# Query LayerNorm as one pass shared between VectorE and ScalarE, with the TensorE start-up order rearranged

A Trainium2 kernel in raw Bass, reviewed for correctness before it was run.

## The reference

~~~python
import numpy as np
import jax
import jax.numpy as jnp
def _softmax(x, axis=-1):
    return jax.nn.softmax(x, axis=axis)
def _gelu(x):
    return jax.nn.gelu(x, approximate=True)
def _silu(x):
    return jax.nn.silu(x)
def _sigmoid(x):
    return jax.nn.sigmoid(x)
def _layernorm(x, axis=-1, eps=1e-05):
    m = jnp.mean(x, axis=axis, keepdims=True)
    v = jnp.var(x, axis=axis, keepdims=True)
    return (x - m) / jnp.sqrt(v + eps)
def _scatter_add(tgt, idx, src, axis=0):
    return tgt.at[idx].add(src)
def _segment_sum(src, seg, n):
    return jax.ops.segment_sum(src, seg, n)
kernel_name = 'mk_flamingo_gated_d1_seqx_r8_90b618'
def setup_inputs(seed: int=0):
    np.random.seed(seed)
    _w = jnp.asarray
    def _rec_inputs():
        import jax
        import jax.numpy as jnp
        _rk = jax.random.key(seed)
        x = 0.0003765 + 1 * jax.random.normal(jax.random.fold_in(_rk, 1), (8, 128, 256), jnp.float32)
        _lenS = 128 - jax.random.randint(jax.random.fold_in(_rk, 7), (8,), 0, max(1, 128 // 4) + 1, jnp.int32)
        _lenS2 = 128 - jax.random.randint(jax.random.fold_in(_rk, 8), (8,), 0, max(1, 128 // 4) + 1, jnp.int32)
        _ctx_2048P = jax.random.normal(jax.random.fold_in(_rk, 11), (8, 16, 256), jnp.float32)
        _ctx_2048c = jax.random.dirichlet(jax.random.fold_in(_rk, 511), 0.3 * jnp.ones((16,), jnp.float32), (8, 128))
        _ctx_2048t = jnp.einsum('bsk,bkd->bsd', _ctx_2048c, _ctx_2048P)
        _ctx_2048t = _ctx_2048t * jax.lax.rsqrt(jnp.mean(jnp.square(_ctx_2048t)) + 1e-12) * 0.953939
        ctx_2048 = -0.000292821 + 1.00034 * (_ctx_2048t + 0.3 * jax.random.normal(jax.random.fold_in(_rk, 611), (8, 128, 256), jnp.float32))
        _g = jax.random.normal(jax.random.fold_in(_rk, 9001), (2, 1), jnp.float32)
        _g = jnp.sign(_g) * jnp.maximum(jnp.abs(_g), 1.0) + (_g == 0) * 1.0
        g_xattn = _g[0]
        g_ffn = _g[1]
        return (x, ctx_2048, g_xattn, g_ffn)
    x, ctx_2048, g_xattn, g_ffn = _rec_inputs()
    def _L0_xattn_setup():
        import jax, jax.numpy as jnp
        import numpy as np
        key = jax.random.key(seed)
        k1, k2, k3, k4, k5 = jax.random.split(key, 5)
        B, D_MODEL, L = (2, 128, 256)
        HEAD_DIM = 8
        H = D_MODEL // HEAD_DIM
        return {'k': jax.random.normal(k1, (B, D_MODEL, L), dtype=jnp.float32), 'v': jax.random.normal(k2, (B, D_MODEL, L), dtype=jnp.float32), 'q': jax.random.normal(k3, (B, D_MODEL, L), dtype=jnp.float32), 'ssm_kernel': jax.random.normal(k4, (H, L), dtype=jnp.float32), 'D': jax.random.normal(k5, (H,), dtype=jnp.float32), 'head_dim': HEAD_DIM}
    _L0_xattn_all = _L0_xattn_setup()
    _L0_xattn_in = {k: v for k, v in _L0_xattn_all.items() if k in ('ssm_kernel', 'D')}
    del _L0_xattn_all
    def _L0_ffn_setup():
        import jax, jax.numpy as jnp
        import numpy as np
        H, I, E = (256, 512, 8)
        B, S = (2, 256)
        key = jax.random.key(seed)
        ks = jax.random.split(key, 5)
        scale = 0.02
        return {'hidden_states': jax.random.normal(ks[0], (B, S, H), dtype=jnp.float32), 'router_w': jax.random.normal(ks[1], (H, E), dtype=jnp.float32) * scale, 'gate_w': jax.random.normal(ks[2], (E, H, I), dtype=jnp.float32) * scale, 'up_w': jax.random.normal(ks[3], (E, H, I), dtype=jnp.float32) * scale, 'down_w': jax.random.normal(ks[4], (E, I, H), dtype=jnp.float32) * scale}
    _L0_ffn_all = _L0_ffn_setup()
    _L0_ffn_in = {k: v for k, v in _L0_ffn_all.items() if k in ('router_w', 'gate_w', 'up_w', 'down_w')}
    del _L0_ffn_all
    return {'x': x, 'ctx_2048': ctx_2048, 'g_xattn': g_xattn, 'g_ffn': g_ffn, 'L0_xattn_ssm_kernel': _L0_xattn_in['ssm_kernel'], 'L0_xattn_D': _L0_xattn_in['D'], 'L0_ffn_router_w': _L0_ffn_in['router_w'], 'L0_ffn_gate_w': _L0_ffn_in['gate_w'], 'L0_ffn_up_w': _L0_ffn_in['up_w'], 'L0_ffn_down_w': _L0_ffn_in['down_w']}
def reference(x, ctx_2048, g_xattn, g_ffn, L0_xattn_ssm_kernel, L0_xattn_D, L0_ffn_router_w, L0_ffn_gate_w, L0_ffn_up_w, L0_ffn_down_w):
    import jax
    import jax.numpy as jnp
    def _L0_xattn_ref(k, v, q, ssm_kernel, D, head_dim):
        import jax, jax.numpy as jnp
        import numpy as np
        B, HD, L = k.shape
        H = HD // head_dim
        fft_size = 2 * L
        k_ = k.reshape(B, H, head_dim, L)
        v_ = v.reshape(B, H, head_dim, L)
        q_ = q.reshape(B, H, head_dim, L)
        kv = jnp.einsum('bhil,bhjl->bijhl', k_, v_)
        kv_f = jnp.fft.rfft(kv, n=fft_size)
        kernel_f = jnp.fft.rfft(ssm_kernel, n=fft_size)
        y = jnp.fft.irfft(kv_f * kernel_f, n=fft_size)[..., :L]
        out = y + kv * D[None, None, None, :, None]
        out = jnp.einsum('bijhl,bhil->bjhl', out, q_)
        out = jnp.transpose(out, (0, 2, 1, 3)).reshape(B, H * head_dim, L)
        return out.astype(k.dtype)
    def _L0_ffn_ref(hidden_states, router_w, gate_w, up_w, down_w):
        import jax, jax.numpy as jnp
        import numpy as np
        H, I, E = (256, 512, 8)
        B, S = (2, 256)
        hidden_shape = hidden_states.shape
        x = hidden_states.reshape(-1, hidden_shape[-1])
        route = jax.nn.sigmoid(x @ router_w)
        max_ind = jnp.argmax(route, axis=1)
        max_prob = jnp.take_along_axis(route, max_ind[:, None], axis=1)
        out = jnp.zeros_like(x)
        num_experts = gate_w.shape[0]
        for e in range(num_experts):
            mask = (max_ind == e)[:, None]
            h = jax.nn.silu(x @ gate_w[e]) * (x @ up_w[e])
            out = out + jnp.where(mask, h @ down_w[e], 0.0)
        out = out * max_prob
        return out.reshape(hidden_shape)
    x = x + jnp.tanh(g_xattn[0]) * _L0_xattn_ref(ctx_2048, ctx_2048, _layernorm(x, axis=-1), L0_xattn_ssm_kernel, L0_xattn_D, 8)
    x = x + jnp.tanh(g_ffn[0]) * _L0_ffn_ref(_layernorm(x, axis=-1), L0_ffn_router_w, L0_ffn_gate_w, L0_ffn_up_w, L0_ffn_down_w)
    return x
_drawn_inputs = setup_inputs
def setup_inputs(seed=0):
    import zlib
    import numpy as np
    out = dict(_drawn_inputs(seed))
    spreads = {}
    factors = {'L0_ffn_router_w': 8.0, 'L0_ffn_gate_w': 8.0, 'L0_ffn_up_w': 8.0, 'L0_ffn_down_w': 8.0}
    for name, (base, spread) in spreads.items():
        noise = np.random.default_rng([zlib.crc32(name.encode()), seed]).standard_normal(out[name].shape)
        drawn = base * np.exp(spread * noise) if base else spread * noise
        out[name] = jnp.asarray(drawn.astype(out[name].dtype))
    for name, factor in factors.items():
        out[name] = (out[name] * factor).astype(out[name].dtype)
    return out
~~~

## The kernel before

This version passed the check below.

~~~python
import concourse.bass as bass
from concourse import mybir
from contextlib import ExitStack
def flamingo_gated_block(nc: bass.Bass, x, ctx, g_xattn, g_ffn, conv_kernel, conv_skip,
                         router_w, gate_w, up_w, down_w, out):
    fp32 = mybir.dt.float32
    bf16 = mybir.dt.bfloat16
    f16 = mybir.dt.float16
    i32 = mybir.dt.int32
    ALU = mybir.AluOpType
    ACT = mybir.ActivationFunctionType
    AX = mybir.AxisListType
    P = 128
    B, C, L = x.shape
    H = conv_kernel.shape[0]
    D = C // H
    LB = L // P
    PAIRS = D * D
    NP = PAIRS * B
    E, _, F = gate_w.shape
    KD = L // P
    KF = F // P
    N = B * C
    FULL = N // P
    NBLK = FULL + E - 1
    TURNS = (NBLK - 1) // 2
    SURE = (FULL - 2) // 2
    assert FULL % 2 == 0 and NBLK == 2 * TURNS + 1
    EPS = 1e-5
    TR = 4
    MEAN, RSTD, COEF = L, L + 1, L + 2
    ROW = L + 3
    SKIP = 4 * N
    stack = ExitStack()
    with stack:
        def sb(name, shape, dt=fp32):
            return stack.enter_context(nc.sbuf_tensor(name, shape, dt))
        def sem(name):
            return stack.enter_context(nc.semaphore(name))
        wg = sb("wg", [P, E, KD, F])
        wu = sb("wu", [P, E, KD, F])
        wd = sb("wd", [P, E, KF, L])
        wr = sb("wr", [P, KD, E])
        xcs = sb("xcs", [P, max(2 * B * L, NBLK * ROW)])
        xs = xcs[:, 0:B * L].rearrange("p (b l) -> p b l", b=B)
        cs = xcs[:, B * L:2 * B * L].rearrange("p (b l) -> p b l", b=B)
        xb = xcs[:, 0:NBLK * ROW].rearrange("p (s r) -> p s r", r=ROW)
        kT = sb("kT", [P, H, LB, D, B])
        qT = sb("qT", [P, H, LB, D, B])
        x2T = kT[:, :, :, :, :].rearrange("p h a d b -> p (h a d b)").rearrange("p (b k c) -> p b k c", b=B, k=KD)
        toep = sb("toep", [P, H, L])
        ring = sb("ring", [P, (TR + 2) * LB * NP])
        kv = ring[:, 0:TR * LB * NP].rearrange("p (t a i j b) -> p t a i j b", t=TR, a=LB, i=D, j=D)
        prod = ring[:, TR * LB * NP:].rearrange("p (t a i j b) -> p t a i j b", t=2, a=LB, i=D, j=D)
        att = sb("att", [P, LB, H, D, B])
        qn = att[:, :, :, :, :].rearrange("p a h j b -> p (a h j b)").rearrange("p (b l) -> p b l", b=B)
        xrow = sb("xrow", [P, B, ROW])
        kpad = sb("kpad", [H, P + L])
        conv_k = sb("conv_k", [H, L])
        skip = sb("skip", [H, 1])
        ident = sb("ident", [P, P])
        tri = sb("tri", [P, P], bf16)
        ones = sb("ones", [P, P], bf16)
        ones_f = sb("ones_f", [P, P])
        wrc = sb("wrc", [P, KD, E])
        gates = sb("gates", [P, 2])
        spare = sb("spare", [P, 1])
        tanhs = sb("tanhs", [P, 2])
        stats = sb("stats", [P, 2, B, 6])
        mv = sb("mv", [P, 2, B, 2])
        std = sb("std", [P, 2, B])
        rstd = sb("rstd", [P, 2, B])
        k_thr = sb("k_thr", [P, NBLK + 1])
        e_score = sb("e_score", [P, E])
        row_num = sb("row_num", [P, P])
        token = sb("token", [P, B])
        turn_row = sb("turn_row", [P, 2, TURNS])
        tri_e = sb("tri_e", [P, E, E])
        z = sb("z", [P, B, E])
        enz = sb("enz", [P, B, E])
        low = sb("low", [P, B])
        top = sb("top", [P, B])
        cand = sb("cand", [P, B, E])
        topc = sb("topc", [P, B])
        oh = sb("oh", [P, B, E], bf16)
        cmpb = sb("cmpb", [P, E, FULL])
        nblk = sb("nblk", [P, E])
        startm = sb("startm", [P, E, E])
        startb = sb("startb", [P, E])
        place = sb("place", [P, B, E])
        row_of = sb("row_of", [P, B])
        over = sb("over", [P, B, NBLK + 1])
        row_in = sb("row_in", [P, B])
        blk_of = sb("blk_of", [P, B])
        at_row = sb("at_row", [P, B, P], f16)
        at_blk = sb("at_blk", [P, B, 2, NBLK], f16)
        miss = sb("miss", [P, NBLK])
        fetch = sb("fetch", [P, NBLK], i32)
        store = sb("store", [P, NBLK], i32)
        cmpp = sb("cmpp", [P, 2, TURNS])
        n_row = sb("n_row", [P, 1])
        n_more = sb("n_more", [P, 2], i32)
        cmps = sb("cmps", [P, NBLK, E])
        blk_expert = sb("blk_expert", [P, NBLK], i32)
        cut = [0]
        def ff(n):
            cut[0] += 2 * n
            return ring[:, cut[0] - 2 * n:cut[0]].rearrange("p (t n) -> p t n", t=2)
        xn, xT, sg, hid, hT, yo = ff(L), ff(L), ff(F), ff(F), ff(F), ff(L)
        banks = stack.enter_context(nc.psum_tensor("banks", [P, 8, 512], fp32))
        bank = [banks[:, i, :] for i in range(8)]
        kpad_dram = nc.dram_tensor("kpad_dram", [H, P + L], fp32).ap()
        rows_dram = nc.dram_tensor("rows_dram", [N, ROW], fp32).ap()
        ctx_in = [sem(f"ctx_in{i}") for i in range(2)]; x_in = [sem(f"x_in{i}") for i in range(2)]; conv_in = sem("conv_in"); gates_in = sem("gates_in")
        wr_in = sem("wr_in"); wts_in = sem("wts_in")
        kpad_zero = sem("kpad_zero"); kpad_full = sem("kpad_full"); kpad_out = sem("kpad_out")
        toep_in = [sem(f"toep_in{i}") for i in range(H // TR)]
        ident_made = sem("ident_made"); ident_zero = sem("ident_zero"); consts_made = sem("consts_made")
        consts_step = sem("consts_step")
        colsum_done = sem("colsum_done"); wrc_made = sem("wrc_made")
        tanh_made = sem("tanh_made")
        ln_step = sem("ln_step"); std_made = sem("std_made"); q_made = sem("q_made")
        k_turned = sem("k_turned"); kT_made = sem("kT_made")
        q_turned = sem("q_turned"); qT_made = sem("qT_made")
        kv_made = [sem(f"kv_made{i}") for i in range(TR)]
        conv_done = [sem(f"conv_done{i}") for i in range(TR)]
        conv_read = [sem(f"conv_read{i}") for i in range(2)]
        prod_made = sem("prod_made")
        att_made = sem("att_made")
        att_turned = sem("att_turned"); x2_made = sem("x2_made"); x2_turned = sem("x2_turned"); x2T_made = sem("x2T_made"); logits_done = sem("logits_done")
        z_made = sem("z_made"); enz_made = sem("enz_made"); route_step = sem("route_step"); top_made = sem("top_made"); onehot_made = sem("onehot_made")
        counts_done = sem("counts_done"); ranks_done = sem("ranks_done"); spots_made = sem("spots_made"); slots_done = sem("slots_done")
        slots_made = sem("slots_made"); experts_made = sem("experts_made")
        rows_made = sem("rows_made"); rows_out = sem("rows_out")
        xb_in = [sem(f"xb_in{i}") for i in range(2)]
        xn_made = sem("xn_made"); xn_turned = sem("xn_turned"); xT_made = sem("xT_made")
        gate_done = sem("gate_done"); up_done = sem("up_done"); silu_made = sem("silu_made")
        hid_made = sem("hid_made"); hid_turned = sem("hid_turned"); hT_made = sem("hT_made")
        down_done = sem("down_done"); y_made = sem("y_made")
        y_out = [sem(f"y_out{i}") for i in range(2)]
        def backwards(ap):
            *outer, (step, n) = ap.ap
            return bass.AP(ap.tensor, ap.offset + step * (n - 1), [*outer, (-step, n)])
        def in_time_blocks(ap, turned=False):
            ap = ap.rearrange("p (a l) -> p a l", a=LB)
            return backwards(ap) if turned else ap
        half = B // 2
        CONSTS = 7
        block = stack.enter_context(nc.Block())
        def steps(eng, one, finish):
            one(1, 1)
            one(2, 0)
            with eng.Fori(1, SURE) as t:
                one(t * 2 + 1, 1)
                one(t * 2 + 2, 0)
            evens = eng.value_load(n_more[0:1, 0:1], min_val=SURE, max_val=TURNS)
            odds = eng.value_load(n_more[0:1, 1:2], min_val=SURE, max_val=TURNS - 1)
            with eng.Fori(SURE, TURNS - 1) as t:
                with eng.If(evens > t):
                    one(t * 2 + 1, 1)
                with eng.If(odds > t):
                    one(t * 2 + 2, 0)
            with eng.If(evens > TURNS - 1):
                one(2 * TURNS - 1, 1)
            with eng.If(evens > odds):
                finish(odds * 2 + 2, 0)
            with eng.If(odds > evens - 1):
                finish(odds * 2 + 1, 1)
        @block.sync
        def _(sp):
            sp.dma_start(conv_k[:, :], conv_kernel).then_inc(conv_in, 16)
            sp.dma_start(skip[:, :], conv_skip.rearrange("(h o) -> h o", o=1)).then_inc(conv_in, 16)
            for i in range(2):
                sp.dma_start(cs[:, i * half:(i + 1) * half],
                             ctx.rearrange("b c l -> c b l")[:, i * half:(i + 1) * half]).then_inc(ctx_in[i], 16)
            sp.wait_ge(kpad_full, 2)
            sp.wait_ge(kpad_zero, 1)
            sp.dma_start(kpad_dram, kpad[:, :]).then_inc(kpad_out, 16)
            for i in range(2):
                sp.dma_start(xs[:, i * half:(i + 1) * half], x.rearrange("b c l -> c b l")[:, i * half:(i + 1) * half]
                             ).then_inc(x_in[i], 16)
            sp.wait_ge(kpad_out, 16)
            for t in range(H // TR):
                sp.dma_start(toep[:, t * TR:(t + 1) * TR, :],
                             bass.AP(kpad_dram.tensor, t * TR * (P + L), [[1, P], [P + L, TR], [1, L]])
                             ).then_inc(toep_in[t], 16)
            with sp.Fori(0, E) as e:
                def of(w):
                    return w[:, bass.ds(e, 1)].rearrange("p o k n -> p (o k) n")
                def row(w, k):
                    return w[bass.ds(e, 1)].rearrange("o (p k) n -> p (o k) n", k=k)
                sp.dma_start(of(wg), row(gate_w, KD)).then_inc(wts_in, 16)
                sp.dma_start(of(wu), row(up_w, KD)).then_inc(wts_in, 16)
                sp.dma_start(of(wd), row(down_w, KF)).then_inc(wts_in, 16)
            sp.wait_ge(rows_made, 1)
            sp.dma_start(rows_dram.rearrange("(b c) r -> c b r", b=B), xrow[:, :, :]).then_inc(rows_out, 16)
        @block.gpsimd
        def _(pool):
            nc.gpsimd.memset(kpad[:, L:L + P], 0.0).then_inc(kpad_zero, 1)
            nc.gpsimd.memset(ident[:, :], 0.0).then_inc(ident_zero, 1)
            pool.wait_ge(ident_zero, 1)
            nc.gpsimd.affine_select(out=ident[:, :], in_=ident[:, :], compare_op=ALU.not_equal, fill=1.0, base=0,
                                    pattern=[[-1, P]], channel_multiplier=1).then_inc(ident_made, 1)
            nc.gpsimd.memset(ones_f[:, :], 1.0).then_inc(consts_step, 1)
            nc.gpsimd.memset(tri[:, :], 1.0).then_inc(consts_step, 1)
            nc.gpsimd.memset(ones[:, :], 1.0).then_inc(consts_step, 1)
            nc.gpsimd.memset(tri_e[:, :, :], float(P)).then_inc(consts_step, 1)
            pool.wait_ge(consts_step, 4)
            nc.gpsimd.affine_select(out=tri[:, :], in_=tri[:, :], compare_op=ALU.is_gt, fill=0.0, base=0,
                                    pattern=[[1, P]], channel_multiplier=-1).then_inc(consts_made, 1)
            nc.gpsimd.affine_select(out=tri_e[:, :, :], in_=tri_e[:, :, :], compare_op=ALU.is_gt, fill=0.0, base=0,
                                    pattern=[[1, E], [-1, E]], channel_multiplier=0).then_inc(consts_made, 1)
            def count(dst, pattern, base=0, per_partition=0):
                nc.gpsimd.iota(dst, pattern=pattern, base=base, channel_multiplier=per_partition,
                               allow_small_or_imprecise_dtypes=True).then_inc(consts_made, 1)
            count(k_thr[:, :], [[P, NBLK + 1]])
            count(e_score[:, :], [[-1, E]], base=E)
            count(row_num[:, :], [[1, P]])
            count(token[:, :], [[C, B]], per_partition=1)
            count(turn_row[:, :, :], [[P, 2], [2 * P, TURNS]], base=2 * P)
            pool.wait_ge(kT_made, 4)
            with pool.Fori(0, H // TR) as t:
                for u in range(TR):
                    h = t * TR + u
                    pool.wait_ge(conv_done[u], t + 1)
                    for a in range(LB):
                        k = kT[:, bass.ds(h, 1), a, :, :].rearrange("p o d b -> p (o d) b")
                        nc.gpsimd.tensor_tensor(kv[:, u, a], k.unsqueeze(2).to_broadcast([P, D, D, B]),
                                                k.unsqueeze(1).to_broadcast([P, D, D, B]),
                                                ALU.mult).then_inc(kv_made[u], 1)
            def gather(s):
                if s >= 2:
                    pool.wait_ge(xb_in[s % 2], 16 * (s // 2))
                pool.indirect_dma_start(out=xb[:, s, :], out_offset=None, in_=rows_dram,
                                        in_offset=bass.IndirectOffsetOnAxis(ap=fetch[:, s:s + 1], axis=0)
                                        ).then_inc(xb_in[s % 2], 16)
            last_token = nc.gpsimd.to_reg(N - 1)
            def send(s):
                pool.wait_ge(y_made, s + 1)
                pool.indirect_dma_start(out=out, out_offset=bass.IndirectOffsetOnAxis(ap=store[:, s:s + 1], axis=0),
                                        in_=yo[:, s % 2, :], in_offset=None, bounds_check=last_token,
                                        oob_is_err=False).then_inc(y_out[s % 2], 16)
            pool.wait_ge(slots_made, 1)
            pool.wait_ge(rows_out, 16)
            for s in range(4):
                gather(s)
            pool.wait_ge(slots_made, 3)
            pool.wait_ge(experts_made, 1)
            more = [pool.value_load(n_more[0:1, 0:1], min_val=SURE, max_val=TURNS),
                    pool.value_load(n_more[0:1, 1:2], min_val=SURE, max_val=TURNS - 1)]
            def if_there(one, s):
                if s < FULL:
                    one(s)
                elif s < NBLK:
                    with pool.If(more[s % 2] > s // 2 - 1):
                        one(s)
            for s in range(NBLK):
                if_there(gather, s + 4)
                if_there(send, s)
            pool.wait_ge(y_out[0], more[0] * 16 + 16)
            pool.wait_ge(y_out[1], more[1] * 16 + 16)
        @block.scalar
        def _(act):
            act.dma_start(wr[:, :, :], router_w.rearrange("(p k) e -> p k e", k=KD)).then_inc(wr_in, 16)
            act.dma_start(gates[:, 0:1], g_xattn.partition_broadcast(P)).then_inc(gates_in, 16)
            act.dma_start(gates[:, 1:2], g_ffn.partition_broadcast(P)).then_inc(gates_in, 16)
            def copy_turned(src, dst, turned, made):
                for i, n in enumerate((0, 2, 1, 3)):
                    a, b0 = n // 2, (n % 2) * half
                    act.wait_ge(turned, i + 1)
                    nc.scalar.activation(dst[:, :, a, :, b0:b0 + half].rearrange("p h d b -> p b h d"),
                                         bank[src + n][:, :].rearrange("p (b h d) -> p b h d", b=half, d=D),
                                         ACT.Copy).then_inc(made, 1)
            def root(n, b0, b1, i):
                act.wait_ge(ln_step, i)
                nc.scalar.activation(std[:, n, b0:b1], std[:, n, b0:b1], ACT.Sqrt).then_inc(std_made, 1)
            copy_turned(0, kT, k_turned, kT_made)
            root(0, 0, half, 1)
            root(0, half, B, 2)
            copy_turned(4, qT, q_turned, qT_made)
            act.wait_ge(gates_in, 32)
            nc.scalar.activation(tanhs[:, :], gates[:, :], ACT.Tanh).then_inc(tanh_made, 1)
            nc.scalar.activation(spare[:, :], std[:, 0, 0:1], ACT.Sqrt)
            for n in range(4):
                act.wait_ge(x2_turned, n + 1)
                nc.scalar.activation(x2T[:, 2 * n:2 * n + 2].rearrange("p b k c -> p (b k c)"), bank[n][:, :],
                                     ACT.Copy).then_inc(x2T_made, 1)
            root(1, 0, B, 3)
            act.wait_ge(z_made, 1)
            nc.scalar.activation(enz[:, :, :], z[:, :, :], ACT.Exp, scale=-1.0).then_inc(enz_made, 1)
            def copy_xT(s, par):
                act.wait_ge(xn_turned, s + 1)
                nc.scalar.activation(xT[:, par, :], bank[4][:, par * L:par * L + L], ACT.Copy).then_inc(xT_made, 1)
            def silu(s, par):
                act.wait_ge(gate_done, s + 1)
                nc.scalar.activation(sg[:, par, :], bank[par][:, :], ACT.Silu).then_inc(silu_made, 1)
            def copy_hT(s, par):
                act.wait_ge(hid_turned, s + 1)
                nc.scalar.activation(hT[:, par, :], bank[5 + par][:, :], ACT.Copy).then_inc(hT_made, 1)
            def one(s, par):
                copy_hT(s - 1, 1 - par)
                silu(s, par)
                copy_xT(s + 1, 1 - par)
            def finish(s, par):
                copy_hT(s - 1, 1 - par)
                silu(s, par)
                copy_hT(s, par)
            copy_xT(0, 0)
            silu(0, 0)
            copy_xT(1, 1)
            act.wait_ge(experts_made, 1)
            steps(act, one, finish)
        @block.vector
        def _(dve):
            for par in range(2):
                dve.sem_inc(conv_read[par], 1)
            dve.wait_ge(conv_in, 32)
            nc.vector.tensor_copy(kpad[:, 0:L - 1], backwards(conv_k[:, 1:L])).then_inc(kpad_full, 1)
            nc.vector.tensor_tensor(kpad[:, L - 1:L], conv_k[:, 0:1], skip[:, :], ALU.add).then_inc(kpad_full, 1)
            own, roots = [0], [0]
            def link(ins):
                own[0] += 1
                ins.then_inc(route_step, 1)
                dve.wait_ge(route_step, own[0])
            def statistics(n, rows, b0, b1):
                for b in range(b0, b1):
                    ins = nc.vector.bn_stats(stats[:, n, b, :], rows[:, b, 0:L])
                link(ins)
                for b in range(b0, b1):
                    ins = nc.vector.bn_aggr(mv[:, n, b, :], stats[:, n, b, :])
                link(ins)
                nc.vector.tensor_scalar(std[:, n, b0:b1], mv[:, n, b0:b1, 1], EPS, None, ALU.add).then_inc(ln_step, 1)
                roots[0] += 1
                dve.wait_ge(std_made, roots[0])
                link(nc.vector.reciprocal(rstd[:, n, b0:b1], std[:, n, b0:b1]))
            for i in range(2):
                dve.wait_ge(x_in[i], 16)
                statistics(0, xs, i * half, (i + 1) * half)
                for b in range(i * half, (i + 1) * half):
                    nc.vector.tensor_scalar(in_time_blocks(qn[:, b, :], True), in_time_blocks(xs[:, b, :]),
                                            mv[:, 0, b, 0:1], rstd[:, 0, b:b + 1],
                                            ALU.subtract, ALU.mult).then_inc(q_made, 1)
            dve.wait_ge(colsum_done, 1)
            for k in range(KD):
                nc.vector.scalar_tensor_tensor(out=wrc[:, k, :], in0=bank[3][:, 0:E], scalar=-1.0 / L,
                                               in1=wr[:, k, :], op0=ALU.mult, op1=ALU.add).then_inc(wrc_made, 1)
            dve.wait_ge(qT_made, 4)
            with dve.Fori(0, H // TR) as t:
                for u in range(TR):
                    h = t * TR + u
                    par = u % 2
                    dve.wait_ge(conv_done[u], t + 2)
                    q = qT[:, bass.ds(h, 1), :, :, :].rearrange("p o a d b -> p (o a d) b")
                    y = banks[:, 2 * par:2 * par + 2, :].rearrange("p a (i j b) -> p (a i) j b", i=D, j=D)
                    nc.vector.tensor_tensor(prod[:, par].rearrange("p a i j b -> p (a i) j b"), y,
                                            q.unsqueeze(2).to_broadcast([P, LB * D, D, B]),
                                            ALU.mult).then_inc(conv_read[par], 1)
                    dve.wait_ge(conv_read[par], t * (TR // 2) + u // 2 + 2)
                    o = att[:, :, bass.ds(h, 1), :, :].rearrange("p a o j b -> p (a o) (j b)")
                    nc.vector.tensor_reduce(o, prod[:, par].rearrange("p a i j b -> p a (j b) i"), AX.X,
                                            ALU.add).then_inc(att_made, 1)
            dve.wait_ge(tanh_made, 1)
            for n in range(4):
                dve.wait_ge(att_turned, n + 1)
                nc.vector.scalar_tensor_tensor(
                    out=xrow[:, 2 * n:2 * n + 2, 0:L].rearrange("p b (a l) -> p b a l", a=LB),
                    in0=backwards(bank[4 + n % 3][:, :].rearrange("p (b a l) -> p b a l", b=2, a=LB)),
                    scalar=tanhs[:, 0:1], in1=xs[:, 2 * n:2 * n + 2, :].rearrange("p b (a l) -> p b a l", a=LB),
                    op0=ALU.mult, op1=ALU.add).then_inc(x2_made, 1)
            dve.wait_ge(x2_made, 4)
            statistics(1, xrow, 0, B)
            nc.vector.tensor_copy(xrow[:, :, MEAN], mv[:, 1, :, 0])
            nc.vector.tensor_copy(xrow[:, :, RSTD], rstd[:, 1, :])
            def over_e(ap):
                return ap.unsqueeze(2).to_broadcast([P, B, E])
            def per_b(ap):
                return ap.unsqueeze(1).to_broadcast([P, B, E])
            dve.wait_ge(logits_done, 4)
            nc.vector.tensor_tensor(z[:, :, :], bank[7][:, 0:B * E].rearrange("p (b e) -> p b e", b=B),
                                    over_e(rstd[:, 1, :]), ALU.mult).then_inc(z_made, 1)
            dve.wait_ge(enz_made, 1)
            dve.wait_ge(consts_made, CONSTS)
            link(nc.vector.tensor_scalar(enz[:, :, :], enz[:, :, :], 1.0, None, ALU.add))
            link(nc.vector.tensor_reduce(low[:, :], enz[:, :, :], AX.X, ALU.min))
            link(nc.vector.tensor_tensor(cand[:, :, :], enz[:, :, :], over_e(low[:, :]), ALU.is_equal))
            nc.vector.reciprocal(top[:, :], low[:, :]).then_inc(top_made, 1)
            link(nc.vector.tensor_tensor(cand[:, :, :], cand[:, :, :], per_b(e_score[:, :]), ALU.mult))
            link(nc.vector.tensor_reduce(topc[:, :], cand[:, :, :], AX.X, ALU.max))
            nc.vector.tensor_tensor(oh[:, :, :], cand[:, :, :], over_e(topc[:, :]),
                                    ALU.is_equal).then_inc(onehot_made, 1)
            dve.wait_ge(top_made, 1)
            nc.vector.tensor_scalar(xrow[:, :, COEF], top[:, :], tanhs[:, 1:2], None, ALU.mult).then_inc(rows_made, 1)
            dve.wait_ge(ranks_done, 1)
            link(nc.vector.tensor_tensor(cmpb[:, :, :], bank[6][:, 0:E].unsqueeze(2).to_broadcast([P, E, FULL]),
                                         k_thr[:, 0:FULL].unsqueeze(1).to_broadcast([P, E, FULL]), ALU.is_gt))
            link(nc.vector.tensor_reduce(nblk[:, :], cmpb[:, :, :], AX.X, ALU.add))
            link(nc.vector.tensor_tensor(startm[:, :, :], nblk[:, :].unsqueeze(1).to_broadcast([P, E, E]),
                                         tri_e[:, :, :], ALU.mult))
            link(nc.vector.tensor_reduce(startb[:, :], startm[:, :, :], AX.X, ALU.add))
            link(nc.vector.tensor_tensor(place[:, :, :], bank[5][:, 0:B * E].rearrange("p (b e) -> p b e", b=B),
                                         per_b(startb[:, :]), ALU.add))
            link(nc.vector.tensor_tensor(place[:, :, :], place[:, :, :], oh[:, :, :], ALU.mult))
            link(nc.vector.tensor_reduce(row_of[:, :], place[:, :, :], AX.X, ALU.add))
            link(nc.vector.tensor_tensor(over[:, :, :], row_of[:, :].unsqueeze(2).to_broadcast([P, B, NBLK + 1]),
                                         k_thr[:, :].unsqueeze(1).to_broadcast([P, B, NBLK + 1]), ALU.is_ge))
            link(nc.vector.tensor_reduce(blk_of[:, :], over[:, :, 1:NBLK], AX.X, ALU.add))
            link(nc.vector.scalar_tensor_tensor(out=row_in[:, :], in0=blk_of[:, :], scalar=-float(P), in1=row_of[:, :],
                                                op0=ALU.mult, op1=ALU.add))
            nc.vector.tensor_tensor(at_blk[:, :, 1, :], over[:, :, 0:NBLK], over[:, :, 1:NBLK + 1],
                                    ALU.subtract).then_inc(spots_made, 1)
            nc.vector.tensor_tensor(at_row[:, :, :], row_in[:, :].unsqueeze(2).to_broadcast([P, B, P]),
                                    row_num[:, :].unsqueeze(1).to_broadcast([P, B, P]),
                                    ALU.is_equal).then_inc(spots_made, 1)
            dve.wait_ge(spots_made, 1)
            nc.vector.tensor_tensor(at_blk[:, :, 0, :], at_blk[:, :, 1, :],
                                    token[:, :].unsqueeze(2).to_broadcast([P, B, NBLK]),
                                    ALU.mult).then_inc(spots_made, 1)
            link(nc.vector.scalar_tensor_tensor(out=n_row[:, :], in0=nblk[:, E - 1:E], scalar=float(P),
                                                in1=startb[:, E - 1:E], op0=ALU.mult, op1=ALU.add))
            nc.vector.tensor_tensor(cmpp[:, :, :], n_row[:, :].unsqueeze(2).to_broadcast([P, 2, TURNS]),
                                    turn_row[:, :, :], ALU.is_gt)
            link(nc.vector.tensor_tensor(cmps[:, :, 1:E], startb[:, 1:E].unsqueeze(1).to_broadcast([P, NBLK, E - 1]),
                                         k_thr[:, 0:NBLK].unsqueeze(2).to_broadcast([P, NBLK, E - 1]), ALU.is_le))
            dve.wait_ge(slots_done, 1)
            nc.vector.tensor_copy(fetch[:, :], bank[7][:, 0:NBLK]).then_inc(slots_made, 1)
            nc.vector.tensor_scalar(miss[:, :], bank[7][:, NBLK:2 * NBLK], -float(SKIP), float(SKIP),
                                    ALU.mult, ALU.add).then_inc(slots_made, 1)
            with nc.allow_low_precision(reason="whole numbers below 2 ** 24"):
                nc.vector.tensor_reduce(n_more[:, :], cmpp[:, :, :], AX.X, ALU.add)
                nc.vector.tensor_reduce(blk_expert[:, :], cmps[:, :, 1:E], AX.X, ALU.add).then_inc(experts_made, 1)
            dve.wait_ge(slots_made, 2)
            nc.vector.tensor_tensor(store[:, :], miss[:, :], bank[7][:, 0:NBLK], ALU.add).then_inc(slots_made, 1)
            def xb_at(s):
                return xb[:, s, :] if isinstance(s, int) else xb[:, bass.ds(s, 1), :].rearrange("p o r -> p (o r)")
            def normalise(s, par, arrived):
                dve.wait_ge(xb_in[par], arrived)
                nc.vector.tensor_scalar(xn[:, par, :], xb_at(s)[:, 0:L], xb_at(s)[:, MEAN:MEAN + 1],
                                        xb_at(s)[:, RSTD:RSTD + 1], ALU.subtract, ALU.mult).then_inc(xn_made, 1)
            def gated(s, par):
                dve.wait_ge(silu_made, s + 1)
                dve.wait_ge(up_done, s + 1)
                nc.vector.tensor_tensor(hid[:, par, :], sg[:, par, :], bank[2 + par][:, :],
                                        ALU.mult).then_inc(hid_made, 1)
            def combine(s, par, sent):
                dve.wait_ge(down_done, s + 1)
                if sent is not None:
                    dve.wait_ge(y_out[par], sent)
                nc.vector.scalar_tensor_tensor(out=yo[:, par, :], in0=bank[7][:, par * L:par * L + L],
                                               scalar=xb_at(s)[:, COEF:COEF + 1], in1=xb_at(s)[:, 0:L],
                                               op0=ALU.mult, op1=ALU.add).then_inc(y_made, 1)
            def one(s, par):
                normalise(s + 1, 1 - par, (s + par) * 8 + 16)
                gated(s, par)
                combine(s - 1, 1 - par, None if isinstance(s, int) and s < 3 else (s - 1 - (1 - par)) * 8)
            def finish(s, par):
                gated(s, par)
                combine(s - 1, 1 - par, (s - 1 - (1 - par)) * 8)
                combine(s, par, (s - par) * 8)
            normalise(0, 0, 16)
            normalise(1, 1, 16)
            gated(0, 0)
            dve.wait_ge(experts_made, 1)
            steps(dve, one, finish)
        @block.tensor
        def _(pe):
            for u in range(TR):
                pe.sem_inc(conv_done[u], 1)
            pe.wait_ge(ident_made, 1)
            for n in (0, 2, 1, 3):
                a, b0 = n // 2, (n % 2) * half
                pe.wait_ge(ctx_in[n % 2], 16)
                for b in range(half):
                    mm = nc.tensor.transpose(bank[n][:, b * C:b * C + C], cs[:, b0 + b, a * P:a * P + P], ident[:, :])
                mm.then_inc(k_turned, 1)
            for n in (0, 2, 1, 3):
                a, b0 = n // 2, (n % 2) * half
                pe.wait_ge(q_made, b0 + half)
                for b in range(half):
                    mm = nc.tensor.transpose(bank[4 + n][:, b * C:b * C + C], qn[:, b0 + b, a * P:a * P + P],
                                             ident[:, :])
                mm.then_inc(q_turned, 1)
            pe.wait_ge(kT_made, 4)
            pe.wait_ge(wr_in, 16)
            pe.wait_ge(consts_step, 4)
            for k in range(KD):
                mm = nc.tensor.matmul(bank[3][:, 0:E], ones_f[:, :], wr[:, k, :], start=(k == 0), stop=(k == KD - 1))
            mm.then_inc(colsum_done, 1)
            for h in range(H):
                t, u, par = h // TR, h % TR, h % 2
                pe.wait_ge(toep_in[t], 16)
                pe.wait_ge(kv_made[u], (t + 1) * LB)
                pe.wait_ge(conv_read[par], h // 2 + 1)
                if h == 1:
                    pe.wait_ge(wrc_made, KD)
                cols = [kv[:, u, a].rearrange("p i j b -> p (i j b)") for a in range(LB)]
                nc.tensor.matmul(bank[2 * par][:, :], toep[:, h, P:L], cols[0], start=True, stop=True)
                nc.tensor.matmul(bank[2 * par + 1][:, :], toep[:, h, 0:P], cols[0], start=True, stop=False)
                nc.tensor.matmul(bank[2 * par + 1][:, :], toep[:, h, P:L], cols[1], start=False,
                                 stop=True).then_inc(conv_done[u], 1)
            pe.wait_ge(att_made, H)
            for n in range(4):
                if n == 3:
                    pe.wait_ge(x2_made, 1)
                for b in range(2):
                    for a in range(LB):
                        mm = nc.tensor.transpose(bank[4 + n % 3][:, (b * LB + a) * P:(b * LB + a) * P + P],
                                                 att[:, a, :, :, 2 * n + b].rearrange("p h j -> p (h j)"),
                                                 ident[:, :])
                mm.then_inc(att_turned, 1)
            def turn_x2(n):
                pe.wait_ge(x2_made, n + 1)
                for b in range(2):
                    for k in range(KD):
                        mm = nc.tensor.transpose(bank[n][:, (b * KD + k) * P:(b * KD + k) * P + P],
                                                 xrow[:, 2 * n + b, k:L:KD], ident[:, :])
                mm.then_inc(x2_turned, 1)
            def logits(n):
                pe.wait_ge(x2T_made, n + 1)
                for b in (2 * n, 2 * n + 1):
                    for k in range(KD):
                        mm = nc.tensor.matmul(bank[7][:, b * E:b * E + E], x2T[:, b, k, :], wrc[:, k, :],
                                              start=(k == 0), stop=(k == KD - 1))
                mm.then_inc(logits_done, 1)
            turn_x2(0)
            for n in range(1, 4):
                turn_x2(n)
                logits(n - 1)
            logits(3)
            pe.wait_ge(onehot_made, 1)
            pe.wait_ge(consts_made, CONSTS)
            nc.tensor.matmul(bank[5][:, 0:B * E], tri[:, :], oh[:, :, :].rearrange("p b e -> p (b e)"),
                             start=True, stop=False)
            for k in range(1, B):
                nc.tensor.matmul(bank[5][:, k * E:B * E], ones[:, :],
                                 oh[:, 0:B - k, :].rearrange("p b e -> p (b e)"), start=False, stop=(k == B - 1))
            for b in range(B):
                mm = nc.tensor.matmul(bank[6][:, 0:E], ones[:, :], oh[:, b, :], start=(b == 0), stop=(b == B - 1))
            mm.then_inc(ranks_done, 1)
            pe.wait_ge(spots_made, 3)
            for b in range(B):
                mm = nc.tensor.matmul(bank[7][:, 0:2 * NBLK], at_row[:, b, :],
                                      at_blk[:, b, :, :].rearrange("p a s -> p (a s)"),
                                      start=(b == 0), stop=(b == B - 1))
            mm.then_inc(slots_done, 1)
            def turn_x(s, par):
                pe.wait_ge(xn_made, s + 1)
                for k in range(KD):
                    mm = nc.tensor.transpose(bank[4][:, par * L + k * P:par * L + k * P + P], xn[:, par, k::KD],
                                             ident[:, :])
                mm.then_inc(xn_turned, 1)
            def expert(s):
                at = blk_expert[0:1, s:s + 1] if isinstance(s, int) else blk_expert[0:1, bass.ds(s, 1)]
                return nc.tensor.value_load(at, min_val=0, max_val=E - 1)
            def gate_up(s, par):
                e = expert(s)
                pe.wait_ge(xT_made, s + 1)
                for w, base, done in ((wg, 0, gate_done), (wu, 2, up_done)):
                    for k in range(KD):
                        mm = nc.tensor.matmul(bank[base + par][:, :], xT[:, par, k * P:k * P + P],
                                              w[:, bass.ds(e, 1), k, :].rearrange("p o f -> p (o f)"),
                                              start=(k == 0), stop=(k == KD - 1))
                    mm.then_inc(done, 1)
            def turn_h(s, par):
                pe.wait_ge(hid_made, s + 1)
                for k in range(KF):
                    mm = nc.tensor.transpose(bank[5 + par][:, k * P:k * P + P], hid[:, par, k::KF], ident[:, :])
                mm.then_inc(hid_turned, 1)
            def down(s, par):
                e = expert(s)
                pe.wait_ge(hT_made, s + 1)
                pe.wait_ge(y_made, s)
                for k in range(KF):
                    mm = nc.tensor.matmul(bank[7][:, par * L:par * L + L], hT[:, par, k * P:k * P + P],
                                          wd[:, bass.ds(e, 1), k, :].rearrange("p o f -> p (o f)"),
                                          start=(k == 0), stop=(k == KF - 1))
                mm.then_inc(down_done, 1)
            def one(s, par):
                turn_h(s - 1, 1 - par)
                gate_up(s, par)
                turn_x(s + 1, 1 - par)
                down(s - 1, 1 - par)
            def finish(s, par):
                turn_h(s - 1, 1 - par)
                gate_up(s, par)
                down(s - 1, 1 - par)
                turn_h(s, par)
                down(s, par)
            pe.wait_ge(experts_made, 1)
            turn_x(0, 0)
            pe.wait_ge(wts_in, 16 * 3 * E)
            gate_up(0, 0)
            turn_x(1, 1)
            steps(pe, one, finish)
_INS = ['x', 'ctx_2048', 'g_xattn', 'g_ffn', 'L0_xattn_ssm_kernel', 'L0_xattn_D', 'L0_ffn_router_w',
        'L0_ffn_gate_w', 'L0_ffn_up_w', 'L0_ffn_down_w']
def kernel(**inputs):
    import numpy as _np
    import concourse.bacc as _bacc
    from concourse import mybir as _mybir
    from concourse.bass_utils import run_bass_kernel_spmd as _run
    nc = _bacc.Bacc("TRN2", target_bir_lowering=False, num_devices=1)
    arrays, args = {}, []
    for name in _INS:
        a = _np.ascontiguousarray(inputs[name])
        arrays[f"in_{name}_dram"] = a
        args.append(nc.dram_tensor(f"in_{name}_dram", a.shape, _mybir.dt.from_np(a.dtype), kind="ExternalInput").ap())
    b, c, l = inputs['x'].shape
    args.append(nc.dram_tensor("out_dram", (b * c, l), _mybir.dt.float32, kind="ExternalOutput").ap())
    flamingo_gated_block(nc, *args)
    r = _run(nc, [arrays], core_ids=[0])
    return r.results[0]["out_dram"].reshape(b, c, l)
~~~

## The change

The first LayerNorm now takes the statistics, square root and reciprocal of all eight batches in one pass instead of two half passes. VectorE normalises the first five batches as before. ScalarE normalises the other three as `Identity(rstd * x + shift)` with `shift = -mean * rstd`. TensorE no longer waits for the queries before the router column sums and the first head's convolution, so that work overlaps the normalisation.

~~~diff
--- before.py
+++ after.py
@@ -69,8 +69,9 @@
         stats = sb("stats", [P, 2, B, 6])
         mv = sb("mv", [P, 2, B, 2])
         std = sb("std", [P, 2, B])
         rstd = sb("rstd", [P, 2, B])
+        shift = sb("shift", [P, B])
         k_thr = sb("k_thr", [P, NBLK + 1])
         e_score = sb("e_score", [P, E])
         row_num = sb("row_num", [P, P])
         token = sb("token", [P, B])
@@ -118,9 +119,9 @@
         ident_made = sem("ident_made"); ident_zero = sem("ident_zero"); consts_made = sem("consts_made")
         consts_step = sem("consts_step")
         colsum_done = sem("colsum_done"); wrc_made = sem("wrc_made")
         tanh_made = sem("tanh_made")
-        ln_step = sem("ln_step"); std_made = sem("std_made"); q_made = sem("q_made")
+        ln_step = sem("ln_step"); std_made = sem("std_made"); q_made = sem("q_made"); q_made_act = sem("q_made_act"); shift_made = sem("shift_made")
         k_turned = sem("k_turned"); kT_made = sem("kT_made")
         q_turned = sem("q_turned"); qT_made = sem("qT_made")
         kv_made = [sem(f"kv_made{i}") for i in range(TR)]
         conv_done = [sem(f"conv_done{i}") for i in range(TR)]
@@ -144,8 +145,9 @@
         def in_time_blocks(ap, turned=False):
             ap = ap.rearrange("p (a l) -> p a l", a=LB)
             return backwards(ap) if turned else ap
         half = B // 2
+        Q_DVE = 5
         CONSTS = 7
         block = stack.enter_context(nc.Block())
         def steps(eng, one, finish):
             one(1, 1)
@@ -270,23 +272,26 @@
                     act.wait_ge(turned, i + 1)
                     nc.scalar.activation(dst[:, :, a, :, b0:b0 + half].rearrange("p h d b -> p b h d"),
                                          bank[src + n][:, :].rearrange("p (b h d) -> p b h d", b=half, d=D),
                                          ACT.Copy).then_inc(made, 1)
-            def root(n, b0, b1, i):
-                act.wait_ge(ln_step, i)
-                nc.scalar.activation(std[:, n, b0:b1], std[:, n, b0:b1], ACT.Sqrt).then_inc(std_made, 1)
+            def root(n):
+                act.wait_ge(ln_step, n + 1)
+                nc.scalar.activation(std[:, n, :], std[:, n, :], ACT.Sqrt).then_inc(std_made, 1)
             copy_turned(0, kT, k_turned, kT_made)
-            root(0, 0, half, 1)
-            root(0, half, B, 2)
+            root(0)
+            act.wait_ge(shift_made, 1)
+            for b in range(Q_DVE, B):
+                nc.scalar.activation(in_time_blocks(qn[:, b, :], True), in_time_blocks(xs[:, b, :]), ACT.Identity,
+                                     scale=rstd[:, 0, b:b + 1], bias=shift[:, b:b + 1]).then_inc(q_made_act, 1)
             copy_turned(4, qT, q_turned, qT_made)
             act.wait_ge(gates_in, 32)
             nc.scalar.activation(tanhs[:, :], gates[:, :], ACT.Tanh).then_inc(tanh_made, 1)
             nc.scalar.activation(spare[:, :], std[:, 0, 0:1], ACT.Sqrt)
             for n in range(4):
                 act.wait_ge(x2_turned, n + 1)
                 nc.scalar.activation(x2T[:, 2 * n:2 * n + 2].rearrange("p b k c -> p (b k c)"), bank[n][:, :],
                                      ACT.Copy).then_inc(x2T_made, 1)
-            root(1, 0, B, 3)
+            root(1)
             act.wait_ge(z_made, 1)
             nc.scalar.activation(enz[:, :, :], z[:, :, :], ACT.Exp, scale=-1.0).then_inc(enz_made, 1)
             def copy_xT(s, par):
                 act.wait_ge(xn_turned, s + 1)
@@ -316,31 +321,32 @@
                 dve.sem_inc(conv_read[par], 1)
             dve.wait_ge(conv_in, 32)
             nc.vector.tensor_copy(kpad[:, 0:L - 1], backwards(conv_k[:, 1:L])).then_inc(kpad_full, 1)
             nc.vector.tensor_tensor(kpad[:, L - 1:L], conv_k[:, 0:1], skip[:, :], ALU.add).then_inc(kpad_full, 1)
-            own, roots = [0], [0]
+            own = [0]
             def link(ins):
                 own[0] += 1
                 ins.then_inc(route_step, 1)
                 dve.wait_ge(route_step, own[0])
-            def statistics(n, rows, b0, b1):
-                for b in range(b0, b1):
+            def statistics(n, rows):
+                for b in range(B):
+                    if n == 0 and b % half == 0:
+                        dve.wait_ge(x_in[b // half], 16)
                     ins = nc.vector.bn_stats(stats[:, n, b, :], rows[:, b, 0:L])
                 link(ins)
-                for b in range(b0, b1):
+                for b in range(B):
                     ins = nc.vector.bn_aggr(mv[:, n, b, :], stats[:, n, b, :])
                 link(ins)
-                nc.vector.tensor_scalar(std[:, n, b0:b1], mv[:, n, b0:b1, 1], EPS, None, ALU.add).then_inc(ln_step, 1)
-                roots[0] += 1
-                dve.wait_ge(std_made, roots[0])
-                link(nc.vector.reciprocal(rstd[:, n, b0:b1], std[:, n, b0:b1]))
-            for i in range(2):
-                dve.wait_ge(x_in[i], 16)
-                statistics(0, xs, i * half, (i + 1) * half)
-                for b in range(i * half, (i + 1) * half):
-                    nc.vector.tensor_scalar(in_time_blocks(qn[:, b, :], True), in_time_blocks(xs[:, b, :]),
-                                            mv[:, 0, b, 0:1], rstd[:, 0, b:b + 1],
-                                            ALU.subtract, ALU.mult).then_inc(q_made, 1)
+                nc.vector.tensor_scalar(std[:, n, :], mv[:, n, :, 1], EPS, None, ALU.add).then_inc(ln_step, 1)
+                dve.wait_ge(std_made, n + 1)
+                link(nc.vector.reciprocal(rstd[:, n, :], std[:, n, :]))
+            statistics(0, xs)
+            nc.vector.scalar_tensor_tensor(out=shift[:, :], in0=mv[:, 0, :, 0], scalar=-1.0, in1=rstd[:, 0, :],
+                                           op0=ALU.mult, op1=ALU.mult).then_inc(shift_made, 1)
+            for b in range(Q_DVE):
+                nc.vector.tensor_scalar(in_time_blocks(qn[:, b, :], True), in_time_blocks(xs[:, b, :]),
+                                        mv[:, 0, b, 0:1], rstd[:, 0, b:b + 1],
+                                        ALU.subtract, ALU.mult).then_inc(q_made, 1)
             dve.wait_ge(colsum_done, 1)
             for k in range(KD):
                 nc.vector.scalar_tensor_tensor(out=wrc[:, k, :], in0=bank[3][:, 0:E], scalar=-1.0 / L,
                                                in1=wr[:, k, :], op0=ALU.mult, op1=ALU.add).then_inc(wrc_made, 1)
@@ -367,9 +373,9 @@
                     in0=backwards(bank[4 + n % 3][:, :].rearrange("p (b a l) -> p b a l", b=2, a=LB)),
                     scalar=tanhs[:, 0:1], in1=xs[:, 2 * n:2 * n + 2, :].rearrange("p b (a l) -> p b a l", a=LB),
                     op0=ALU.mult, op1=ALU.add).then_inc(x2_made, 1)
             dve.wait_ge(x2_made, 4)
-            statistics(1, xrow, 0, B)
+            statistics(1, xrow)
             nc.vector.tensor_copy(xrow[:, :, MEAN], mv[:, 1, :, 0])
             nc.vector.tensor_copy(xrow[:, :, RSTD], rstd[:, 1, :])
             def over_e(ap):
                 return ap.unsqueeze(2).to_broadcast([P, B, E])
@@ -471,22 +477,15 @@
                 pe.wait_ge(ctx_in[n % 2], 16)
                 for b in range(half):
                     mm = nc.tensor.transpose(bank[n][:, b * C:b * C + C], cs[:, b0 + b, a * P:a * P + P], ident[:, :])
                 mm.then_inc(k_turned, 1)
-            for n in (0, 2, 1, 3):
-                a, b0 = n // 2, (n % 2) * half
-                pe.wait_ge(q_made, b0 + half)
-                for b in range(half):
-                    mm = nc.tensor.transpose(bank[4 + n][:, b * C:b * C + C], qn[:, b0 + b, a * P:a * P + P],
-                                             ident[:, :])
-                mm.then_inc(q_turned, 1)
             pe.wait_ge(kT_made, 4)
             pe.wait_ge(wr_in, 16)
             pe.wait_ge(consts_step, 4)
             for k in range(KD):
                 mm = nc.tensor.matmul(bank[3][:, 0:E], ones_f[:, :], wr[:, k, :], start=(k == 0), stop=(k == KD - 1))
             mm.then_inc(colsum_done, 1)
-            for h in range(H):
+            def convolve(h):
                 t, u, par = h // TR, h % TR, h % 2
                 pe.wait_ge(toep_in[t], 16)
                 pe.wait_ge(kv_made[u], (t + 1) * LB)
                 pe.wait_ge(conv_read[par], h // 2 + 1)
@@ -496,8 +495,20 @@
                 nc.tensor.matmul(bank[2 * par][:, :], toep[:, h, P:L], cols[0], start=True, stop=True)
                 nc.tensor.matmul(bank[2 * par + 1][:, :], toep[:, h, 0:P], cols[0], start=True, stop=False)
                 nc.tensor.matmul(bank[2 * par + 1][:, :], toep[:, h, P:L], cols[1], start=False,
                                  stop=True).then_inc(conv_done[u], 1)
+            convolve(0)
+            for n in (0, 2, 1, 3):
+                a, b0 = n // 2, (n % 2) * half
+                pe.wait_ge(q_made, min(b0 + half, Q_DVE))
+                if b0 + half > Q_DVE:
+                    pe.wait_ge(q_made_act, b0 + half - Q_DVE)
+                for b in range(half):
+                    mm = nc.tensor.transpose(bank[4 + n][:, b * C:b * C + C], qn[:, b0 + b, a * P:a * P + P],
+                                             ident[:, :])
+                mm.then_inc(q_turned, 1)
+            for h in range(1, H):
+                convolve(h)
             pe.wait_ge(att_made, H)
             for n in range(4):
                 if n == 3:
                     pe.wait_ge(x2_made, 1)
~~~

## The check

The check is the build for the chip, then a run in the instruction-level simulator with its race detector on. The run must end, and the outputs must be finite and agree with the reference within bounds. The ways it can end:

A. it passes
B. a data race: two accesses to the same memory (SBUF, PSUM or DRAM) that nothing orders, a PSUM bank conflict among them
C. a semaphore race: a wait that different increments can meet, or an increment or clear that is not ordered with a wait and can change what the wait sees
D. deadlock or hang: instructions wait on each other for ever, whether the build finds the cycle, the simulator stops, or the run times out
E. NaN or inf turns up in an output or on the way
F. wrong values: finite, but they differ from the reference by more than the check allows
G. a read of memory that was never written or still holds another tile's data, or an access out of bounds
H. the build refuses the kernel: no space, an operand or instruction that the hardware rules do not allow, or a check of the builder such as low-precision accumulation
I. the chip stops the program with an error

## The review, before the run

Sizes: B=8, C=128, L=256, H=16, D=8, LB=2, KD=2, half=4, Q_DVE=5.

**Shift and rstd, DVE to ACT.** The reciprocal goes through `link`, so `rstd[:, 0, :]` has landed before the `scalar_tensor_tensor` that writes `shift`. That instruction raises `shift_made`, and ACT does `act.wait_ge(shift_made, 1)` before reading `scale=rstd` and `bias=shift`. ACT does not wait on `x_in`, but DVE waited on both halves inside `statistics`, so `shift_made` carries that order to ACT's reads of `xs`. `shift` is written in full and never reused.

**qn.** DVE writes b=0..4 and ACT writes b=5..7, in disjoint 256-element rows.
- For n=0 and n=2, PE waits `q_made >= 4` and reads b=0..3.
- For n=1 and n=3 it waits `q_made >= min(8,5) = 5` and `q_made_act >= 3`, and reads b=4..7.
- The increments are exactly 5 and 3, each semaphore from one engine.

**qn aliases att.** The first `att` write is behind DVE's `dve.wait_ge(qT_made, 4)`. That needs all four `q_turned`, hence every PE read of `qn` and every ACT write to it. Moving the transposes after `convolve(0)` keeps this.

**std, ln_step, std_made.** There is now one increment per LayerNorm. `root(0)` waits for 1 and `root(1)` for 2; DVE waits `n + 1`. `own` still counts each `link`. The later `spare` read of `std[:, 0, 0:1]` follows the `q_turned` waits, which come after DVE's `std_made` wait.

**PSUM.**
- The k transposes fill banks 0-3, and PE waits `kT_made >= 4` before anything new.
- The column sum uses bank 3 and `convolve(0)` uses banks 0 and 1.
- The q transposes use banks 4-7, so DVE's read of bank 3 meets no PE write there.
- `convolve(1)` is the next writer of bank 3 and still has `pe.wait_ge(wrc_made, KD)`.
- `convolve(2)` needs `conv_read[0] >= 2`, so head 0's result stays until DVE has read it.

**Deadlock.** `convolve(0)` needs three things:
- `toep_in[0]`, which comes from the kpad chain, whose DVE part stands before the statistics;
- `kv_made[0] >= 2`, where Pool needs `kT_made` and the seeded `conv_done[0]`;
- `conv_read[0] >= 1`, which is seeded.

None depends on the queries. DVE's `colsum_done` wait comes after its five rows, and PE produces the sum before any query wait. ACT finishes its three rows before waiting on `q_turned`, and PE does not wait on `qT_made`. There is no cycle. Pool may refill kv slot 0 for t=1 earlier, but only after `conv_done[0] >= 2`, which `convolve(0)`'s last matmul raises.

**Build rules.** `shift` adds 32 bytes per partition to about 196 KiB, against the roughly 208 KiB usable by the Trainium skill's SBUF page. There are two more semaphores. All operands start at partition 0. Input and output of the new activation are both [128, 2, 128]. The Trainium skill's ScalarE page allows per-partition pointers for both scale and bias and lists identity in every table set, so no wrong set can be active.

**Numerics.** `rstd*x - mean*rstd` differs from `(x-mean)*rstd` by rounding only, since the mean is near 0. The time reversal is built by the same `in_time_blocks(..., True)`. A change near 1e-7 flips a routing choice only at an almost exact tie.

**Least trusted place.** The new activation has a reversed output step and two pointer operands on ScalarE. The reversed pattern was used only on VectorE before. Operand steps are signed fields of the access pattern, and nothing in the pages forbids a negative one on this engine. If it failed, it would be a refusal by the builder. The second suspicion is the transitive order for ACT's reads of `xs`, which the `x_in` waits and `shift_made` close.

Chances: A 92%, B 2%, C 1%, D 1%, E 0.5%, F 1%, G 0.5%, H 1.5%, I 0.5%.

Forecast: A

## The result

The version passed the check.

## Which parts matter

Each of these was run through the same check:

- the change without its part at lines 274 to 288 (from `def root(n, b0, b1, i):`) of the kernel before: deadlocked ("DeadlockException: Deadlock detected! / simulate(): machine quiescent with 25 timeline(s) still parked — deadlock: /   core 0 I-1188: parked on DeviceAcquire { device: Engine { engine: PE, component: WAIT_STAGE }, role: OTHER, parts: DeviceParts { mask: 65535, mode: 0 } }")

## Why

The change holds because the split rows and the new `shift` have semaphores of their own with matching counts, the merged passes have recounted waits, and each wait stands where its raise can still be reached.

**Split rows.** DVE raises `q_made` five times and ACT raises `q_made_act` three times. PE waits `pe.wait_ge(q_made, min(b0 + half, Q_DVE))`, which is 4 for blocks 0 and 2 and 5 for blocks 1 and 3. For the last two it adds `pe.wait_ge(q_made_act, b0 + half - Q_DVE)`, which is 3. Leaving the old `q_made` wait at 8 would ask for three increments that DVE no longer makes (not run).

**Inputs of the new activation.** `link` on the reciprocal makes DVE wait before `shift` is computed, and that instruction raises `shift_made`. ACT's `act.wait_ge(shift_made, 1)` therefore covers `rstd`, `shift` and, through DVE's `x_in` waits, `xs`. Raising `shift_made` from an earlier instruction would leave ACT's read of `shift` unordered (not run).

**Reused bytes.** `qn` shares `att`, and `xs` shares `xcs` with `xb`, which the gathers overwrite. ACT's rows lead to `q_made_act`, the PE transposes, `q_turned`, `qT_made`, and then `dve.wait_ge(qT_made, 4)`. The first `att` write and the later `slots_made` that admits the gathers both stand behind that wait on DVE.

**PE order.** `convolve(0)` uses banks 0 and 1, the column sum bank 3, and the query transposes banks 4 to 7. `convolve(0)` needs `conv_read[0] >= 1`, which is seeded. The transposes could not move past `convolve(2)`. It needs `conv_read[0] >= 2`, whose raise stands in DVE's head loop after the `qT_made` wait. ACT can raise `qT_made` only after those transposes (counted, not run).

**The run without ACT's part decides one point.** With the old ACT code and the new DVE and PE code, these are the positions:
- On ACT, `root(0, half, B, 2)` stands before `copy_turned(4, qT, q_turned, qT_made)`. It waits for `ln_step` 2.
- On DVE, the first raise of `ln_step` now covers all eight batches. The second is in `statistics(1, xrow)`, after `dve.wait_ge(qT_made, 4)` and the head loop.
- On PE, the `q_made_act` wait stands after `convolve(0)` and before heads 1 to 15.

So ACT waits for a raise that DVE reaches only after `qT_made`, and ACT raises `qT_made` only after that same wait. PE separately waits for `q_made_act`, which nothing then raises. The simulator reported "machine quiescent with 25 timeline(s) still parked" and named PE at its `WAIT_STAGE`. That agrees with the count, though the message names no semaphore.

**Numerics.** `rstd*x - mean*rstd` equals the old form up to rounding, and the output stayed within bounds.

**Not settled.** The PE and DVE parts were not left out separately. No timing is shown, so neither the gain nor the choice of five rows is supported. The margin to a routing tie for other seeds is not shown.

## On a chip

The pass leaves open how a chip handles the new ScalarE write with a reversed output step and two per-partition pointer operands: nothing shown is a chip run of that form. By the code, the new cross-engine reads all sit behind semaphore waits, and the DVE read of bank 3 and the q transposes use different banks, so the bank rule of the Trainium skill's PSUM page is met for that pair.

## The review in hindsight

The forecast was right. The deciding step was the deadlock paragraph, which listed what `convolve(0)` needs and found that "None depends on the queries", together with the exact split "The increments are exactly 5 and 3". The remark on one `ln_step` increment per LayerNorm is the pairing whose loss, along with the missing `q_made_act`, explains the deadlock in the run without ACT's part.

There is one real gap. The review followed ACT's new reads of `xs` only on the arrival side, through `x_in` and `shift_made`. It did not say what keeps those reads ahead of the later gathers into `xb`, which lies in the same `xcs` bytes. The chain through `q_made_act`, `q_turned`, `qT_made` and `slots_made` closes it. The place given least trust, the reversed activation on ScalarE, was accepted by the build and gave values within bounds in the simulator.

## What to carry to other kernels

When work of one engine is split over two, give each its own completion semaphore and recompute every consumer's threshold from the new counts. When two increments are merged into one, change every waiter with it: the run with the old ScalarE code against the new counts deadlocked, though it also lacked the `q_made_act` raises, which would have stopped PE on their own. Before moving a consumer later in an engine's order, check that nothing placed ahead of it needs a result that this consumer feeds.
